# A change to a kernel

A Trainium2 kernel in Tile. Each change is traced through the code before it is run; then its result is given, and at the end why.

## The inputs

The reference program's inputs, by name, type and shape:

~~~text
x: float32 [4, 64, 64, 256]
L0_conv_in_w: float32 [256, 256]
L0_conv_in_b: float32 [256]
L0_conv_out_w: float32 [256, 256]
L0_conv_out_b: float32 [256]
L0_conv_off_w: float32 [256, 144]
L0_conv_off_b: float32 [144]
L0_conv_mask_w: float32 [256, 72]
L0_conv_mask_b: float32 [72]
L0_conv_dw_k: float32 [256, 1, 3, 3]
L0_conv_bn_g: float32 [256]
L0_conv_bn_b: float32 [256]
L0_conv_bn_m: float32 [256]
L0_conv_bn_v: float32 [256]
L1_attn_Wt: float32 [256, 32]
L1_attn_Wx: float32 [32, 256]
L1_attn_bh: float32 [32]
L1_attn_Wa: float32 [32, 1]
L1_attn_ba: float32 [1]
L1_ffn_attention_mask: float32 [8, 1, 1, 4096]
L1_ffn_wr: float32 [256, 1]
L1_ffn_br: float32 [1]
L1_ffn_w1: float32 [256, 1024]
L1_ffn_b1: float32 [1024]
L1_ffn_w2: float32 [1024, 256]
L1_ffn_b2: float32 [256]
~~~

## The kernel

This version passes the check below. Parts that the changes do not touch are left out, as marked.

~~~python
import functools
from contextlib import ExitStack, contextmanager
from types import SimpleNamespace
import concourse.bass as bass
import concourse.tile as tile
from concourse import mybir
from concourse._compat import with_exitstack
from concourse.masks import make_identity
F32 = mybir.dt.float32
R32 = mybir.dt.float32r
I32 = mybir.dt.int32
AF = mybir.ActivationFunctionType
ALU = mybir.AluOpType
AX = mybir.AxisListType
PSUM = bass.MemoryType.PSUM
P = 128
NB, H, W, C = 4, 64, 64, 256
L = H * W
NT = L // P
CC = C // P
G, K2 = 8, 9
GP = G * K2
CG = C // G
GH = G // CC
PITCH = 66
NPOS = (H + 4) * PITCH + 4
SLAB = 8
WIN = 5
QX, QY = 16, 8
WX, WY = QX + WIN - 1, QY + WIN - 1
HALF = WX // 2 * WY
RUN = ((WIN - 1) * WY + WIN) * G
SLOTS = 4
STEPS = 7 * (H // QY) * (W // QX) + 12
LEAD = 2
U = 32
QB = 512
NQ = L // QB
PVB = 8
KC = 128
REACH = 40.0
KH = 2048
FF = 1024
NSEL = L // 2 - 1
NSORT = L // 2
@with_exitstack
def layers_kernel(ctx: ExitStack, tc: tile.TileContext, a, out: bass.AP):
# ... lines 48 to 52 left out
    def scratch(name, shape, dtype=F32):
        return [nc.dram_tensor(f"{name}{n}", shape, dtype, kind="Internal").ap() for n in range(NB)]
# ... lines 55 to 58 left out
    band_d = [nc.dram_tensor(f"band{i}", [P, 2 * HALF * G], F32, kind="Internal").ap() for i in range(SLOTS)]
# ... lines 60 to 66 left out
    const = ctx.enter_context(tc.tile_pool(name="const", bufs=1))
    def load_const(pool, name, shape, src):
        t = pool.tile(shape, F32, name=name)
        nc.sync.dma_start(out=t, in_=src)
        return t
    def load_columns(pool, name, src):
        n = src.shape[0] // P
        return load_const(pool, name, [P, n, 1], src.rearrange("(k p o) -> p k o", p=P, o=1))
    def load_rows(pool, name, src):
        return load_const(pool, name, [P, src.shape[0]], src.partition_broadcast(P))
    ident = const.tile([P, P], F32, name="ident")
    make_identity(nc, ident)
    eps5 = const.tile([P, 1], F32, name="eps5")
    nc.vector.memset(eps5, 1e-5)
    one_c = const.tile([P, 1], F32, name="one_c")
    nc.vector.memset(one_c, 1.0)
    large = const.tile([P, NB], I32, name="large")
    wide = const.tile([1, NB], I32, name="wide")
    omax = const.tile([P, NB, NT], F32, name="omax")
    tmv = const.tile([P, NT, 2], F32, name="tmv")
    wr = load_rows(const, "wr", a["L1_ffn_wr"].rearrange("d o -> (d o)"))
    br = load_rows(const, "br", a["L1_ffn_br"])
    txy = const.tile([P, 2, GP], F32, name="txy")
    gi = const.tile([P, GP], F32, name="gi")
    with tc.tile_pool(name="iot", bufs=1) as iot:
        it = iot.tile([P, 3, GP], I32, name="it")
# ... lines 93 to 97 left out
    def inv_std(pool, var, n, tag):
        r = pool.tile([P, n], F32, tag=tag, name=tag)
        nc.scalar.activation(r, var, AF.Sqrt, bias=eps5)
        nc.vector.reciprocal(r, r)
        return r
    cb = ctx.enter_context(tc.tile_pool(name="cb", bufs=1))
# ... lines 104 to 106 left out
    wqk = cb.tile([P, CC, 4, U], F32, name="wqk")
    bqk = cb.tile([P, 1], F32, name="bqk")
    wa2 = cb.tile([P, 1], F32, name="wa2")
# ... lines 110 to 118 left out
    top = cb.tile([P, 1], F32, name="top")
    nshift = cb.tile([P, 1], F32, name="nshift")
# ... lines 121 to 124 left out
    sel = cb.tile([P, 2, P], F32, name="sel")
    csel = cb.tile([P, 2], F32, name="csel")
    with tc.tile_pool(name="selp", bufs=1) as sp, tc.tile_pool(name="ps_c", bufs=2, space=PSUM) as ps_c:
        wxr = load_const(sp, "wxr", [U, C], a["L1_attn_Wx"])
        for k in range(CC):
            px = ps_c.tile([P, U], F32, tag="pw", name="px")
# ... lines 131 to 134 left out
        ip = sp.tile([P, 2], I32, name="ip")
        fp = sp.tile([P, 2], F32, name="fp")
# ... lines 137 to 140 left out
        grp = sp.tile([P, 4], F32, name="grp")
        bit = sp.tile([P, P], I32, name="bit")
        bitf = sp.tile([P, P], F32, name="bitf")
        acc = sp.tile([P, P], F32, name="acc")
        for blk, (size, first, count) in enumerate(((5, 0, 4), (6, 20, 2))):
# ... lines 146 to 166 left out
            pc = ps_c.tile([P, 1], F32, tag="pw", name="pc")
# ... lines 168 to 174 left out
    below = cb.tile([P, P], F32, name="below")
# ... lines 176 to 179 left out
    ones = cb.tile([P, P], F32, name="ones")
    nc.vector.memset(ones, 1.0)
    tok = cb.tile([P, NT, 2], F32, name="tok")
    slotr = cb.tile([P, P], F32, name="slotr")
    spare = cb.tile([P, 1], F32, name="spare")
    part = cb.tile([P, 1], I32, name="part")
    nibble = cb.tile([P, 15], I32, name="nibble")
    nc.gpsimd.iota(nibble, pattern=[[1, 15]], base=1, channel_multiplier=0)
    with tc.tile_pool(name="iot2", bufs=1) as iot:
        it = iot.tile([P, NT], I32, name="it2")
# ... lines 190 to 192 left out
        it3 = iot.tile([P, P], I32, name="it3")
# ... lines 194 to 198 left out
    def rows(i):
        return slice(i * P, (i + 1) * P)
    S = SimpleNamespace(gather=True, hold=False, fills=None, left=0, tables=[], listing=True)
    @contextmanager
    def scope(*pools):
        with ExitStack() as st:
            for name, bufs, psum in pools:
                kw = {"space": PSUM} if psum else {}
                setattr(S, name, st.enter_context(tc.tile_pool(name=name, bufs=bufs, **kw)))
            yield
            for name, _, _ in pools:
                delattr(S, name)
    keep = tc.keep_in_program_order
    in_order = mybir.DependencyInfo(mybir.DependencyClass.Sync, mybir.DependencyReason.DATA)
    class Pinned:
        def __init__(self, engine):
            self.engine = engine
        def __getattr__(self, name):
            op = getattr(self.engine, name)
            return lambda *args, **kw: keep(op(*args, **kw))
    pinned = Pinned(nc.vector)
    def offsets_and_weights(images, slab):
# ... lines 221 to 223 left out
        inb2 = ca.tile([P, C], F32, name="inb2")
        inbl = ca.tile([P, C], F32, name="inbl")
        inside = ca.tile([P, PITCH + P + 1], F32, name="inside")
# ... lines 227 to 235 left out
        def by_offset(dst, both, masks):
            for o in range(2):
                nc.vector.tensor_copy(
                    dst[:, o * GP : (o + 1) * GP].rearrange("p (s g) -> p s g", g=G),
                    both.rearrange("p (g s o) -> p o s g", s=K2, o=2)[:, o],
                )
            nc.vector.tensor_copy(
                dst[:, 2 * GP :].rearrange("p (s g) -> p s g", g=G), masks.rearrange("p (g s) -> p s g", s=K2)
            )
        womr = S.a_ld.tile([P, CC, 3 * GP], F32, tag="xt", name="womr")
        nc.sync.dma_start(out=womr[:, :, : 2 * GP], in_=a["L0_conv_off_w"].rearrange("(k p) f -> p k f", p=P))
        nc.sync.dma_start(out=womr[:, :, 2 * GP :], in_=a["L0_conv_mask_w"].rearrange("(k p) f -> p k f", p=P))
        wom = ca.tile([P, CC, 3 * GP], F32, name="wom")
        for k in range(CC):
            by_offset(wom[:, k], womr[:, k, : 2 * GP], womr[:, k, 2 * GP :])
        ombr = S.a_ld.tile([P, 3 * GP], F32, tag="xt", name="ombr")
        nc.sync.dma_start(out=ombr[:, : 2 * GP], in_=a["L0_conv_off_b"].partition_broadcast(P))
        nc.sync.dma_start(out=ombr[:, 2 * GP :], in_=a["L0_conv_mask_b"].partition_broadcast(P))
        omb = ca.tile([P, 1, 3 * GP], F32, name="omb")
# ... lines 255 to 262 left out
        bnsh = ca.tile([P, CC], F32, name="bnsh")
        nc.vector.tensor_mul(bnsh, bns, bnm.rearrange("p k o -> p (k o)"))
        nc.vector.tensor_sub(bnsh, bnb.rearrange("p k o -> p (k o)"), bnsh)
        gavg = ca.tile([P, P // 8, 8], F32, name="gavg")
# ... lines 267 to 272 left out
        w5b = [ca.tile([P, slab, WIN, WY * G], F32, name=f"w5{i}") for i in range(2)]
        for w5 in w5b:
            nc.gpsimd.memset(w5, 0.0)
        diag = ca.tile([P, CC, K2, P], F32, name="diag")
# ... lines 277 to 279 left out
        def front(n):
            xn = S.a_xn.tile([P, CC, PITCH, PITCH], F32, tag="xn", name="xn")
# ... lines 282 to 286 left out
            st = S.a_sm.tile([P, CC, 8, 6], F32, tag="st", name="st")
            mv = S.a_sm.tile([P, CC, 2], F32, tag="mv", name="mv")
            gm = S.a_sm.tile([P, CC], F32, tag="gm", name="gm")
            gv = S.a_sm.tile([P, CC], F32, tag="gv", name="gv")
            gavgf = gavg.rearrange("p a b -> p (a b)")
            xts, ptfs, pgs = {}, {}, []
            def load(s):
                xts[s] = S.a_ld.tile([P, 4, C], F32, tag="xt", name="xt")
                nc.sync.dma_start(
                    out=xts[s], in_=x_d[n, s * 512 : (s + 1) * 512].rearrange("(t p) c -> p t c", p=P)
                )
            def turned(s):
# ... lines 299 to 303 left out
                for k in range(CC):
                    pt = S.a_t.tile([P, 4, P], F32, tag="pt", name="pt")
# ... lines 306 to 315 left out
            def counted(s):
                for k, ptf in enumerate(ptfs.pop(s)):
                    vec.bn_stats(st[:, k, s, :], ptf)
            def of_group(src):
                pgs.append(S.a_t.tile([P, CC], F32, tag="pt", name="pg"))
                pe.matmul(pgs[-1], gavgf, src, start=True, stop=True)
            def means():
                for k in range(CC):
                    vec.bn_aggr(mv[:, k, :], st[:, k].rearrange("p s f -> p (s f)"))
            def variances():
                vec.tensor_copy(gm, pgs[0])
                vec.tensor_sub(gv, mv[:, :, 0], gm)
                vec.tensor_mul(gv, gv, gv)
                vec.tensor_add(gv, gv, mv[:, :, 1])
            def normalised():
                gr = inv_std(S.a_sm, pgs[1], CC, "gr")
                vec.scalar_tensor_tensor(gm, gm, -1.0, gr, ALU.mult, ALU.mult)
                for k in range(CC):
                    inner = xn[:, k, 1 : 1 + H, 1 : 1 + W]
                    nc.scalar.activation(
                        inner, inner, AF.Identity, bias=gm[:, k : k + 1], scale=gr[:, k : k + 1]
                    )
# ... lines 338 to 349 left out
        for s, (one, two, three, four) in front(images[0]).items():
            for step in (one, three, two, four):
                step()
        def image(at):
# ... lines 354 to 356 left out
            def projection(s):
                for i in range(8 * s, 8 * s + 8 + s // 3):
# ... lines 359 to 361 left out
                    pm = S.a_m.tile([P, C], F32, tag="pm", name="pm")
# ... lines 363 to 369 left out
                    xt = S.a_ld.tile([P, C], F32, tag="xt1", name="xt1", bufs=3)
# ... lines 371 to 378 left out
            def pairs(i):
                q0 = LEAD + 2 * PITCH + i * P
                x2 = S.a_ld.tile([P, 2, C], F32, tag="x2", name="x2", bufs=3)
                nc.sync.dma_start(
                    out=x2.rearrange("p c e -> p (c e)"),
                    in_=bass.AP(xt_d[n].tensor, xt_d[n].offset + q0 * C, [[C, P], [1, 2 * C]]),
                )
                tb = S.a_ld.tile([P, G, 2, CG], F32, tag="tb", name="tb", bufs=2)
                nc.scalar.copy(tb.rearrange("p g c e -> p c g e"), x2.rearrange("p c (g e) -> p c g e", g=G))
                nc.scalar.dma_start(out=tabw[q0 : q0 + P], in_=tb.rearrange("p g c e -> p (g c e)"))
            x1s, raws = {}, {}
            def convolution(s):
                x1 = S.a_wk.tile([P, CC, slab * P], F32, tag="x1", name="x1")
                x1s[s] = x1
                r0 = 2 * slab * s
                for k in range(CC):
# ... lines 395 to 406 left out
                    for o in range(0, slab * P, 512):
                        pc = S.a_m.tile([P, 8, W], F32, tag="pm", name="pc")
# ... lines 409 to 418 left out
            def taps(s):
                x1 = x1s.pop(s)
                raw = S.a_wk.tile([P, slab, 3 * GP], F32, tag="raw", name="raw")
                for t in range(0, slab, 2):
                    po = S.a_m.tile([P, 2, 3 * GP], F32, tag="pm", name="po")
# ... lines 424 to 433 left out
                red = S.a_sm.tile([P, slab, G, 1], F32, tag="red", name="red")
# ... lines 435 to 439 left out
            def window(s):
# ... lines 441 to 448 left out
                hat = S.a_w1p.tile([P, 3, slab, 2 * GP], F32, tag="hat", name="hat")
# ... lines 450 to 460 left out
                for ey in range(3):
                    mxy = S.a_w1p.tile([P, 3, slab, GP], F32, tag="mxy", name="mxy")
# ... lines 463 to 481 left out
        after = {}
# ... lines 483 to 515 left out
    def positions(fl, vec):
        pp = S.ps_m.tile([P, 2, NT], F32, tag="pm", name="pp")
        nc.tensor.matmul(pp[:, 0, :], below, fl, start=True, stop=True)
        nc.tensor.matmul(pp[:, 1, :], ones, fl, start=True, stop=True)
        before = [S.two.tile([P, NT], F32, tag=f"bf{i}", name=f"bf{i}") for i in range(2)]
# ... lines 521 to 530 left out
    def list_tokens(n):
        fl = S.two.tile([P, NT], F32, tag="fl", name="fl")
# ... lines 533 to 538 left out
        pl = S.ps_m.tile([P, 2], F32, tag="pm", name="pl")
        for i in range(NT):
            if i % 2 == 0:
                oh = S.sb.tile([P, 2, P], F32, tag="oh", name="oh")
# ... lines 543 to 547 left out
        ls = S.two.tile([P, 2], F32, tag="ls", name="ls")
        nc.vector.tensor_copy(ls, pl)
        uf = S.smp.tile([P, 1], F32, tag="uf", name="uf")
# ... lines 551 to 554 left out
    def exact_rows(n, uf, out_rows):
        ui = S.smp.tile([P, 1], I32, tag="ui", name="ui")
        nc.vector.tensor_copy(ui, uf)
        rf = S.smp.tile([P, 1], F32, tag="rf", name="rf")
        nc.vector.tensor_scalar(rf, uf, float(L - 1), None, ALU.min)
        ri = S.smp.tile([P, 4], I32, tag="rii", name="rii")
# ... lines 561 to 565 left out
        hw = S.smp.tile([P, 2], F32, tag="hw", name="hw")
        nc.vector.tensor_copy(hw, ri[:, 2:4])
        rw = S.dn.tile([P, 3 * GP], F32, tag="rw", name="rw")
# ... lines 569 to 572 left out
        xr = S.sb.tile([P, C], F32, tag="xre", name="xre", bufs=1)
# ... lines 574 to 578 left out
        pos = S.dn.tile([P, 2, GP], F32, tag="pos", name="pos")
# ... lines 580 to 585 left out
        ti = S.dn.tile([P, 2, GP], I32, tag="tii", name="tii")
        fl = S.dn.tile([P, 2, GP], F32, tag="flo", name="flo")
        gt = S.dn.tile([P, 2, GP], F32, tag="gtt", name="gtt")
# ... lines 589 to 598 left out
        wg = S.dn.tile([P, GP, 2, 2], F32, tag="wg", name="wg")
# ... lines 600 to 604 left out
        so = S.dn.tile([P, G, CG], F32, tag="so", name="so")
        for g in range(G):
            ga = S.dn.tile([P, K2, 2, 2, CG], F32, tag="ga", name="ga")
# ... lines 608 to 627 left out
        pt = S.ps_m.tile([P, CC, P], F32, tag="pm", name="pso")
# ... lines 629 to 631 left out
        sT = S.dn.tile([P, CC, P], F32, tag="sT", name="sT")
        nc.vector.tensor_copy(sT, pt)
        yield True
        pm = S.ps_m.tile([P, C], F32, tag="pm", name="pme")
        for k in range(CC):
            nc.tensor.matmul(pm, sT[:, k, :], outw[:, k, :], start=(k == 0), stop=(k == CC - 1))
        tt = S.dn.tile([P, C], F32, tag="tte", name="tte")
        nc.vector.tensor_add(tt, xr, outb)
        nc.vector.tensor_add(tt, pm, tt)
        out_rows.append((ui, tt))
    def put_rows(n, ui, tt):
        nc.gpsimd.indirect_dma_start(
            out=t_d[n], out_offset=bass.IndirectOffsetOnAxis(ap=ui, axis=0), in_=tt, in_offset=None
        )
    def sample_image(n, deep=1):
        S.left = STEPS
        exact, single, held = [], None, {}
# ... lines 649 to 652 left out
        def at(i):
            ty, tx = divmod(i, W // QX)
            return slice(QY * ty, QY * (ty + 1)), slice(QX * tx, QX * (tx + 1)), QY * ty, QX * tx
        def weights(i):
            ys, xs, _, _ = at(i)
            slot = band_d[i % SLOTS]
            pitch = 2 * HALF * G
            nc.sync.dma_start(
                out=bass.AP(slot.tensor, slot.offset, [[QX * pitch + G, QY], [pitch + WY * G, QX], [1, RUN]]),
                in_=wc_d[n].rearrange("(y x) c -> y x c", x=W)[ys, xs],
            )
            for b in range(2):
                wq = held[i, "w", b] = S.dn.tile([P, HALF * G], F32, tag="wq", name="wq", bufs=3)
                nc.sync.dma_start(out=wq, in_=slot[:, b * HALF * G : (b + 1) * HALF * G])
        def places(i):
            ys, xs, y0, x0 = at(i)
            for b in range(2):
                xw = held[i, "x", b] = S.dn.tile([P, C], F32, tag="xw", name="xw", bufs=4)
                q0 = LEAD + y0 * PITCH + x0 - 1 + b * WX // 2
                nc.sync.dma_start(
                    out=xw[:HALF],
                    in_=bass.AP(xt_d[n].tensor, xt_d[n].offset + q0 * C, [[C, WX // 2], [PITCH * C, WY], [1, C]]),
                )
            xr = held[i, "r"] = S.dn.tile([P, C], F32, tag="xr", name="xr", bufs=2)
            nc.sync.dma_start(out=xr, in_=x_d[n].rearrange("(y x) c -> y x c", x=W)[ys, xs])
            keep(nc.gpsimd.tensor_add(xr, xr, outb))
        def turned(i, f, b):
            pt = S.ps_m.tile([P, 4, P], F32, tag="pm", name="ptq")
            wq = held[i, "w", b].rearrange("p (q g) -> p g q", g=G)
            for g in range(4):
                keep(nc.tensor.transpose(pt[:HALF, g, :], wq[:, 4 * f + g, :], ident))
            def drain():
                wt = held[i, "t", f, b] = S.dn.tile([P, 4 * P], F32, tag="wt", name="wt", bufs=4)
                keep(nc.vector.tensor_copy(wt[:HALF], pt[:HALF].rearrange("p g q -> p (g q)")))
            return drain
        def summed(i, f):
            pm = S.ps_m.tile([P, P], F32, tag="pm", name="pmq")
# ... lines 690 to 697 left out
            def drain():
                if f == 0:
                    held[i, "a"] = S.dn.tile([P, CC, P], F32, tag="ac", name="ac", bufs=2)
                keep(nc.vector.tensor_copy(held[i, "a"][:, f, :], pm))
            return drain
        def sent(i):
            po = S.ps_m.tile([P, C], F32, tag="pm", name="poq")
            ac = held.pop((i, "a"))
            for f in range(CC):
                keep(nc.tensor.matmul(po, ac[:, f, :], outw[:, f, :], start=(f == 0), stop=(f == CC - 1)))
            def drain():
                ys, xs, _, _ = at(i)
                xr = held.pop((i, "r"))
                keep(nc.vector.tensor_add(xr, po, xr))
                nc.sync.dma_start(out=t_d[n][:L].rearrange("(y x) c -> y x c", x=W)[ys, xs], in_=xr)
            return drain
# ... lines 714 to 722 left out
        drains = []
        def fill(op):
            drains.append(op[0](*op[1:]) if op else lambda: None)
        for k, op in enumerate(order):
# ... lines 727 to 750 left out
        S.left = 0
    def sample_any(n):
# ... lines 753 to 755 left out
        ):
            cur = S.two.tile([P, 1], F32, tag="cur", name="cur")
# ... lines 758 to 764 left out
    def normalise(v, mv):
        r = inv_std(S.two, mv[:, :, 1], NT, "lnr")
        for i in range(NT):
            nc.vector.tensor_scalar(
                v[:, i, :C], v[:, i, :C], mv[:, i, 0:1], r[:, i : i + 1], ALU.subtract, ALU.mult
            )
    def row_stats(mv, row, vec=nc.vector):
        st = S.sb.tile([P, 6], F32, tag="st", name="st2")
        vec.bn_stats(st, row)
        vec.bn_aggr(mv, st)
    def load_tokens(v, src):
        for s in range(8):
            nc.sync.dma_start(
                out=v[:, 4 * s : 4 * s + 4, :C],
                in_=src[s * 512 : (s + 1) * 512].rearrange("(t p) c -> p t c", p=P),
            )
    def transpose4(dst, src, vec=nc.vector):
        pt = S.ps_d.tile([P, CC, 512], F32, tag="d", name="ptt")
        for k in range(CC):
            for t in range(4):
                nc.tensor.transpose(pt[:, k, t * P : (t + 1) * P], src[:, t, k * P : (k + 1) * P], ident)
        vec.tensor_copy(dst, pt)
    def attention_prep(n, v, vec):
# ... lines 788 to 790 left out
        mv = S.two.tile([P, NT, 2], F32, tag="mv", name="mv1")
# ... lines 792 to 796 left out
        nm = S.two.tile([P, NT], F32, tag="lnm", name="lnm")
# ... lines 798 to 801 left out
        least = S.two.tile([P, 8], F32, tag="least", name="least")
        pqs, mms, pks = {}, {}, {}
        def units(s):
            vT = S.rp.tile([P, CC, 512], F32, tag="r", name="vT")
            transpose4(vT, v[:, 4 * s : 4 * s + 4, :], vec)
            pqs[s] = S.ps_n.tile([P, 512], F32, tag="n", name="pq")
            for k in range(CC):
                nc.tensor.matmul(
                    pqs[s], wqk[:, k].rearrange("p j u -> p (j u)"), vT[:, k, :],
                    start=(k == 0), stop=(k == CC - 1),
                )
        def below_zero(s):
            mms[s] = S.sb.tile([P, 512], F32, tag="mm", name="mm", bufs=1)
            vec.tensor_scalar(mms[s], pqs.pop(s), bqk, 0.0, ALU.add, ALU.min)
        def feature(pk, name):
            full = S.rp.tile([P, 2, 512], F32, tag="r", name=f"{name}l")
            high = S.rp.tile([P, 2, 512], F32, tag="r", name=f"{name}h")
            S.tables.append(nc.scalar.activation(full, pk, AF.Exp))
            S.tables.append(nc.scalar.activation(high.bitcast(R32), pk, AF.Exp))
            return full, high
        def put(five, six, t, o):
            for blk, dsts in enumerate((five, six)):
                for dst in dsts:
                    nc.scalar.dma_start(out=dst[:, o], in_=t[:, blk, :])
        def products(s):
            mm = mms.pop(s)
            for which, half in (("k", slice(2 * U, 4 * U)), ("q", slice(0, 2 * U))):
                pk = S.ps_d.tile([P, 2, 512], F32, tag="d", name="pk")
                for blk in range(2):
                    nc.tensor.matmul(pk[:, blk, :], sel[half, blk, :], mm[half], start=True, stop=True)
                pks[s, which] = pk
                fes[s, which] = feature(pk, which)
        k5, k6 = (d[n].rearrange("(h s) g c -> h (s g) c", h=3) for d in (k5_d, k6_d))
        q5, q6, n5, n6 = (d[n].rearrange("(h s) g c -> h (s g) c", h=2) for d in (q5_d, q6_d, n5_d, n6_d))
        def halves(s):
# ... lines 837 to 842 left out
            nl = S.rp.tile([P, 2, 512], F32, tag="r", name="nl")
            nh = S.rp.tile([P, 2, 512], F32, tag="r", name="nh")
# ... lines 845 to 851 left out
        def rests(s):
            o = slice(s * 512, (s + 1) * 512)
            put((k5[1],), (k6[1],), fes.pop((s, "k"))[0], o)
            put((q5[1],), (q6[1],), fes.pop((s, "q"))[0], o)
            put((n5[1],), (n6[1],), fes.pop((s, "n"))[0], o)
# ... lines 857 to 876 left out
        ls = S.two.tile([P, 1], F32, tag="lsm", name="lsm")
        vec.tensor_reduce(ls, least, AX.X, ALU.min)
        pl = S.ps_n.tile([1, P], F32, tag="n", name="plm")
        nc.tensor.matmul(pl, ls, ident, start=True, stop=True)
        lo = S.two.tile([1, 2], F32, tag="lo", name="lo")
# ... lines 882 to 886 left out
    def attention(n, v, beside):
        load = keep(nc.scalar.preload_act_table_set("natural_log_exp_and_others"))
        for ins in S.tables[-24:]:
            tc.add_manual_dep(load.ins, ins.ins.name, in_order, reason="table of functions")
        S.tables.clear()
        qs, ks = {}, {}
        def slot():
            return S.qp.tile([P, 512], F32, tag="q", name="qf")
        def queries(q, which, pair):
            o = slice(q * QB, (q + 1) * QB)
            for g in (2 * pair - 2, 2 * pair - 1):
                t = qs[q, which, g] = slot()
                if pair < 3:
                    for half in range(2):
                        nc.sync.dma_start(
                            out=t[2 * U * half : 2 * U * (half + 1)], in_=(q5_d, n5_d)[which][n][:, g, o]
                        )
                else:
                    nc.sync.dma_start(out=t, in_=(q6_d, n6_d)[which][n][:, g - 4, o])
        def keys(b):
# ... lines 907 to 909 left out
            kf = S.kp.tile([P, 8, KC], F32, tag="kf", name="kf")
# ... lines 911 to 920 left out
        def product(dst, b, which, g):
            moving = qs[b // NT, which, g].bitcast(R32)
            blocks = (g,) if g < 4 else (g, g + 2)
            for i, blk in enumerate(blocks):
                keep(nc.tensor.matmul(
                    dst, ks[b][:, blk, :].bitcast(R32), moving, start=(i == 0), stop=(i == len(blocks) - 1)
                ))
        def below_line(b, pair):
            d = S.ps_d.tile([P, 2, 512], F32, tag="d", name="d")
            for j in range(2):
                product(d[:, j, :], b, 0, 2 * pair - 2 + j)
            if pair == 3 and b % NT == NT - 1 and b + 1 < nb:
                for which, p in ((0, 3), (1, 1), (1, 2)):
                    queries(b // NT + 1, which, p)
            return d
        def above_line(b, pair, j):
            nn = S.ps_n.tile([P, 512], F32, tag="n", name="nn")
            product(nn, b, 1, 2 * pair - 2 + j)
            if pair == 3 and j == 1 and b % NT == NT - 1 and b + 1 < nb:
                queries(b // NT + 1, 1, 3)
            return nn
        def quotient(r, nn, j):
            keep(nc.vector.tensor_tensor(r[:, j, :], nn, r[:, j, :], ALU.mult))
        ets, acc, pend, due, rest, late = {}, {}, [], [], [], [0]
        def weigh(b):
            keep(nc.scalar.activation(ets[b], ets[b], AF.Exp))
            if b % PVB == PVB - 1:
                pend.extend((b - PVB + 1, j, h) for j in range(4) for h in range(4))
        def gather_values():
            if not pend:
                return
            b0, j, h = pend.pop(0)
            q, k0 = divmod(b0, NT)
            if h == 0:
                pv_t = S.ps_v.tile([P, C + 1], F32, tag="pv", name="pv")
                acc["pv"] = pv_t
            pv = acc["pv"]
            hp = PVB // 4
            for i in range(h * hp, (h + 1) * hp):
                keep(nc.tensor.matmul(
                    pv, ets[b0 + i][:, rows(j)], v[:, k0 + i, :], start=(i == 0), stop=(i == PVB - 1)
                ))
            if h == 3:
                due.append((q, k0, j, pv))
        def hand_over():
            if not due:
                if rest:
                    if len(rest) == late[0]:
                        late[0] -= 1
                    rest.pop(0)()
                return
            q, k0, j, pv = due.pop(0)
            if j == 0 and k0 == 0:
                ac_t = S.ap.tile([P, 4, C + 1], F32, tag="acv", name="acv")
                acc["sum"] = ac_t
            ac = acc["sum"]
            if k0 == 0:
                keep(nc.vector.tensor_copy(ac[:, j, :], pv))
            else:
                keep(nc.vector.tensor_add(ac[:, j, :], ac[:, j, :], pv))
            if k0 == NT - PVB:
                i = 4 * q + j
                tr = S.sb.tile([P, C], F32, tag="tr", name="tr", bufs=4)
                nc.sync.dma_start(out=tr, in_=t_d[n][rows(i)])
                t2 = S.sb.tile([P, C], F32, tag="tt", name="t2", bufs=4)
                def divide():
                    es = S.sb.tile([P, 1], F32, tag="es", name="es")
                    keep(nc.vector.reciprocal(es, ac[:, j, C:]))
                    keep(nc.vector.scalar_tensor_tensor(t2, ac[:, j, :C], es, tr, ALU.mult, ALU.add))
                    nc.sync.dma_start(out=t2_d[n][rows(i)], in_=t2)
                rest.insert(len(rest) - late[0], divide)
                rest.append(lambda: row_stats(tmv[:, i, :], t2, pinned))
                late[0] += 1
        nb = NQ * NT
# ... lines 995 to 998 left out
        second = 0.0
        rs, ds, ns = {}, {}, {}
        def emit(op, b):
            nonlocal second
            p = int(op[1]) if op[1:2].isdigit() else 0
            if op[0] == "D":
                ds[b, p] = below_line(b, p)
            elif op[0] == "N":
                ns[b, op] = above_line(b, p, "ab".index(op[2]))
            elif op[0] == "L":
                rs[b, p] = S.rp.tile([P, 2, 512], F32, tag="r", name="r")
                keep(nc.scalar.activation(rs[b, p], ds.pop((b, p)), AF.Ln))
            elif op[0] == "E":
                keep(nc.scalar.activation(rs[b, p], rs[b, p], AF.Exp, scale=-1.0))
            elif op[0] == "m":
                quotient(rs[b, p], ns.pop((b, "N" + op[1:])), "ab".index(op[2]))
            elif op == "s12":
                keep(nc.gpsimd.tensor_tensor(rs[b, 1], rs[b, 1], rs[b, 2], ALU.add))
            elif op == "s3a":
                keep(nc.gpsimd.tensor_tensor(rs[b, 1][:, 0], rs[b, 1][:, 0], rs[b, 3][:, 0], ALU.add))
            elif op == "s3b":
                keep(nc.vector.tensor_add(rs[b, 1][:, 1], rs[b, 1][:, 1], rs[b, 3][:, 1]))
            elif op == "sum":
                et = S.ep.tile([P, 512], F32, tag="et", name="et")
                keep(nc.vector.tensor_add(et, rs[b, 1][:, 0], rs[b, 1][:, 1]))
                ets[b] = et
            elif op == "W":
                weigh(b)
            elif op[0] == "V":
                gather_values()
            elif op == "out":
                hand_over()
            elif op == "side":
                emit("fill", b)
                for side in beside:
                    next(side, None)
            elif op == "fill":
                while S.fills:
                    S.fills.pop(0)()
            elif op == "again":
                second += max(S.left / max(nb - 6 - b, 1) - 1, 0)
                if second >= 1:
                    second = min(second - 1, 1)
                    emit("side", b)
        order = [
            [("L2", 0), ("L1", 0), ("E2", 0), ("E1", 0), ("L3", 0), ("E3", 0), ("W", 2)],
            [("N1a", 1), ("D2", 0), ("N1b", 1), ("Va", 3), ("N2a", 1), ("D1", 0), ("N2b", 1), ("N3a", 1), ("Vb", 3),
             ("D3", 0), ("N3b", 1), ("fill", 0)],
            [("m1a", 1), ("m1b", 1), ("m2a", 1), ("side", 0), ("s3b", 2), ("again", 1), ("m2b", 1), ("sum", 2),
             ("m3a", 1), ("m3b", 1), ("out", 3)],
            [("s12", 1), ("s3a", 1)],
        ]
        needs = {
            "L": ["D{p}"], "E": ["L{p}"], "m": ["E{p}", "N{p}{h}"], "s12": ["m1a", "m1b", "m2a", "m2b"],
            "s3a": ["s12", "m3a"], "s3b": ["s12", "m3b"], "sum": ["s3a", "s3b"], "W": ["sum"], "V": ["W"],
            "out": ["Vb"], "fill": ["side"],
        }
        rings = {
            "D": (2, lambda op, b: [("L" + op[1], b)]),
            "N": (2, lambda op, b: [("m" + op[1:], b)]),
            "L": (6, lambda op, b: [{"1": ("sum", b), "2": ("s12", b), "3": ("s3b", b)}[op[1]]]),
        }
        used = {k: [] for k in rings}
        lanes = [[] for _ in order]
        done = set()
        def ready(op, b):
            p = op[1:2]
            for need in needs.get(op, needs.get(op[0], [])):
                if (need.format(p=p, h=op[2:]), b) not in done:
                    return False
            if op == "Va" and b and ("out", b - 1) not in done:
                return False
            if op[0] in rings and len(used[op[0]]) >= rings[op[0]][0]:
                size, ends = rings[op[0]]
                return all(end in done for end in ends(*used[op[0]][-size]))
            return True
        S.fills = []
        for step in range(nb + 4):
            if step < nb and step % NT == NT // 2 and step // NT + 1 < NQ:
                queries(step // NT + 1, 0, 2)
                queries(step // NT + 1, 0, 1)
# ... lines 1080 to 1082 left out
            while True:
                went = False
                for lane in lanes:
                    while lane and ready(*lane[0]):
                        op, b = lane.pop(0)
                        emit(op, b)
                        done.add((op, b))
                        if op[0] in rings:
                            used[op[0]].append((op, b))
# ... lines 1092 to 1095 left out
        while pend or due or rest:
            hand_over()
            for _ in range(4):
                gather_values()
        emit("fill", nb)
        S.fills = None
        for side in beside:
            for _ in side:
                pass
    def attention_any(n):
        num = nc.values_load(wide[0:1, n : n + 1], min_val=0, max_val=2)
        with tc.If(num > 0), scope(
            ("one", 1, 0), ("two", 2, 0), ("sb", 2, 0), ("thp", 4, 0), ("ps_a", 1, 1), ("ps_d", 1, 1), ("ps_m", 2, 1)
        ):
            wt4 = S.one.tile([P, CC, 4, U], F32, name="wt4")
            wx4 = S.one.tile([P, CC, 4, U], F32, name="wx4")
            bh4 = S.one.tile([P, 1], F32, name="bh4")
            wa4 = S.one.tile([P, 1], F32, name="wa4")
# ... lines 1114 to 1119 left out
            wsel = S.one.tile([P, 8, U], F32, name="wsel")
            nc.gpsimd.memset(wsel, 1.0)
            for base, sign in ((0, 1), (U - 1, -1)):
                nc.gpsimd.affine_select(
                    out=wsel, in_=wsel, compare_op=ALU.is_ge, fill=0.0, base=base,
                    pattern=[[128 * sign, 8], [-U * sign, U]], channel_multiplier=sign,
                )
            nc.vector.tensor_scalar(wsel, wsel, wa4, None, ALU.mult)
            v = S.one.tile([P, NT, C], F32, name="va")
            load_tokens(v, t_d[n])
            mv = S.two.tile([P, NT, 2], F32, tag="mv", name="mva")
# ... lines 1131 to 1133 left out
            kT = S.one.tile([P, L], F32, name="kT")
            for s in range(8):
                vT = S.two.tile([P, CC, 512], F32, tag="vT", name="vTa")
                transpose4(vT, v[:, 4 * s : 4 * s + 4, :])
                pk = S.ps_m.tile([P, 512], F32, tag="pm", name="pka")
# ... lines 1139 to 1144 left out
            al = S.one.tile([P, L], F32, name="al")
            cur = S.one.tile([P, 1], F32, name="cura")
            nc.vector.tensor_copy(cur, part)
            with tc.For_i(0, NT, 1):
                ui = S.two.tile([P, 1], I32, tag="uia", name="uia")
                nc.vector.tensor_copy(ui, cur)
                nc.vector.tensor_scalar(cur, cur, float(P), None, ALU.add)
                tr = S.sb.tile([P, C], F32, tag="tra", name="tra")
# ... lines 1153 to 1155 left out
                m1 = S.two.tile([P, 2], F32, tag="m1", name="m1")
                row_stats(m1, tr)
                r1 = inv_std(S.two, m1[:, 1:2], 1, "r1")
                vq = S.sb.tile([P, C], F32, tag="vq", name="vq")
                nc.vector.tensor_scalar(vq, tr, m1[:, 0:1], r1, ALU.subtract, ALU.mult)
                pt = S.ps_m.tile([P, CC, P], F32, tag="pm", name="pta")
                for k in range(CC):
                    nc.tensor.transpose(pt[:, k, :], vq[:, rows(k)], ident)
                vqT = S.sb.tile([P, CC, P], F32, tag="vqT", name="vqT")
                nc.vector.tensor_copy(vqT, pt)
                pq = S.ps_m.tile([P, P], F32, tag="pm", name="pqa")
# ... lines 1167 to 1171 left out
                qb = S.sb.tile([P, U], F32, tag="qb", name="qb")
# ... lines 1173 to 1176 left out
                mx = S.sb.tile([P, 8], F32, tag="mx", name="mx")
                for h in range(L // KH):
                    pa = [S.ps_a.tile([P, 512], F32, tag=f"pa{c}", name=f"pa{c}") for c in range(4)]
                    for s in range(8):
                        for cg in range(4):
                            q = 8 * cg + s
                            th = S.thp.tile([P, KH], F32, tag="th", name="th")
# ... lines 1184 to 1197 left out
                nm = S.sb.tile([P, 1], F32, tag="nm", name="nm")
                nc.vector.tensor_reduce(nm, mx, AX.X, ALU.max, negate=True)
                es = S.sb.tile([P, 1], F32, tag="es", name="esa")
                nc.scalar.activation(al, al, AF.Exp, bias=nm, accum_out=es)
                nc.vector.reciprocal(es, es)
                pv = S.ps_a.tile([P, C], F32, tag="pa0", name="pva")
                for b in range(8):
                    pt = S.ps_m.tile([P, 4, P], F32, tag="pm", name="pe")
                    for c in range(4):
                        nc.tensor.transpose(pt[:, c, :], al[:, rows(4 * b + c)], ident)
                    eT = S.sb.tile([P, 4, P], F32, tag="eT", name="eT")
# ... lines 1209 to 1214 left out
                t2 = S.sb.tile([P, C], F32, tag="t2a", name="t2a")
# ... lines 1216 to 1222 left out
    def kth_largest(wa, vec):
        junk = S.one.tile([P, 15, NT], F32, name="kjunk")
        def total(part, n):
            pc = S.ps_m.tile([P, n], F32, tag="pm", name="pcn")
            nc.tensor.matmul(pc, ones, part, start=True, stop=True)
            return pc
        part = S.two.tile([P, 15], F32, tag="kp", name="kpart")
        vec.tensor_scalar(junk[:, 0, :], wa, 0.0, None, ALU.is_ge, ALU.add, accum_out=part[:, 0:1])
        sg = S.one.tile([P, 3], F32, name="ksg")
# ... lines 1232 to 1234 left out
        x = S.one.tile([P, 1, NT], F32, name="kx")
        vec.tensor_scalar(x[:, 0, :], wa, sg[:, 2:3], None, ALU.mult)
        th = S.one.tile([P, 1], I32, name="kth")
        vec.memset(th, 0)
        for shift in range(28, -1, -4):
            m = 7 if shift == 28 else 15
            cand = S.two.tile([P, 15, 1], I32, tag="kc", name="kcand")
# ... lines 1242 to 1246 left out
            part = S.two.tile([P, 15], F32, tag="kp", name="kpart")
            vec.tensor_reduce(part[:, :m], junk[:, :m], AX.X, ALU.add)
            fl = S.two.tile([P, 15], F32, tag="kf", name="kflag")
            dg = S.two.tile([P, 1], F32, tag="kd", name="kdigit")
# ... lines 1251 to 1253 left out
            di = S.two.tile([P, 1], I32, tag="ki", name="kdi")
# ... lines 1255 to 1257 left out
        res = S.one.tile([P, 1], F32, name="kres")
        vec.tensor_scalar(res, th.bitcast(F32), sg[:, 2:3], None, ALU.mult)
        return res
    def feed_forward(n, vec):
        v = S.one.tile([P, NT, C + 4], F32, tag="big", name="v2")
# ... lines 1263 to 1267 left out
        tdot = S.one.tile([P, NT], F32, name="tdot")
        for i in range(NT):
            pr = S.sb.tile([P, C], F32, tag="tte", name="pr")
# ... lines 1271 to 1274 left out
        nm = S.one.tile([P, NT], F32, name="nmf")
        vec.scalar_tensor_tensor(nm, tmv[:, :, 0], -1.0, r, ALU.mult, ALU.mult)
        sw = S.one.tile([P, 1], F32, name="sumwr")
        vec.tensor_reduce(sw, wr, AX.X, ALU.add)
        wa = S.one.tile([P, NT], F32, name="wa")
        part2 = S.one.tile([P, NT], F32, name="part2")
# ... lines 1281 to 1283 left out
        r1 = S.one.tile([P, NT], F32, name="r1f")
# ... lines 1285 to 1288 left out
        gt = S.one.tile([P, NT], F32, name="gtf")
        eq = S.one.tile([P, NT], F32, name="eqf")
        cg = S.one.tile([P, 1], F32, name="cgf")
        vec.tensor_scalar(gt, wa, th, None, ALU.is_gt, ALU.add, accum_out=cg)
        vec.tensor_scalar(eq, wa, th, None, ALU.is_equal)
        pg = S.ps_m.tile([P, 1], F32, tag="pm", name="pgt")
        nc.tensor.matmul(pg, ones, cg, start=True, stop=True)
        need = S.one.tile([P, 1], F32, name="need")
# ... lines 1297 to 1301 left out
        other = S.one.tile([P, NT], F32, name="otherf")
# ... lines 1303 to 1306 left out
        ri = S.one.tile([P, NT], I32, name="rif")
# ... lines 1308 to 1318 left out
        for i in range(NT):
            if i % 2 == 0:
                base = S.sb.tile([P, 2, C], F32, tag="base", name="base", bufs=3)
# ... lines 1322 to 1329 left out
        big = S.one.tile([P, NT * (C + 4)], F32, tag="big", name="big")
        nh, nx, nv = FF // P * 512, 4 * (C + 4), 4 * C
        hT = big[:, :nh].rearrange("p (f q) -> p f q", q=512)
        held = {}
        def chunk(s):
# ... lines 1335 to 1341 left out
            for ins in put:
                tc.add_manual_dep(get.ins, ins.name, in_order, reason="rows in order")
            si = S.two.tile([P, 4], I32, tag="si", name="si")
# ... lines 1345 to 1349 left out
            xT = S.row.tile([P, CC, 512], F32, tag="vT", name="xT")
# ... lines 1351 to 1359 left out
        for s in range(NSORT // 512):
            xs, vs, si, xT = held.pop(s)
            for f in range(FF // P):
                ph = S.ps_m.tile([P, 512], F32, tag="pm", name="ph")
# ... lines 1364 to 1367 left out
            for t in range(4):
                py = S.ps_m.tile([P, C], F32, tag="pm", name="py")
# ... lines 1370 to 1384 left out
    with scope(("one", 1, 0)):
        edge = 2 * (PITCH + 1) * C
        zm = S.one.tile([P, 2 * HALF * G], F32, name="zm")
# ... lines 1388 to 1395 left out
        for slot in band_d:
            nc.scalar.dma_start(out=slot, in_=zm)
    with scope(
        ("a_one", 1, 0), ("a_xn", 2, 0), ("a_ld", 2, 0), ("a_wk", 2, 0), ("a_w1p", 1, 0), ("a_sm", 2, 0),
        ("smp", 2, 0), ("two", 2, 0), ("sb", 2, 0), ("dn", 1, 0), ("a_t", 2, 1), ("a_m", 3, 1), ("ps_m", 3, 1),
    ):
        slabs = NT * 2 // SLAB
        S.listing = S.gather = False
        first = sample_image(0, 3)
        for at, i in enumerate(offsets_and_weights(range(NB), SLAB // 2)):
            if i == slabs + 1:
                S.listing = S.gather = True
            for _ in range((2, 2, 2, 1, 1)[at % 5] if i < slabs else (2, 2, 2, 2, 1)[at % 5]):
                next(first, None)
        for _ in first:
            pass
    sample_any(0)
    for n in range(NB):
        with scope(("att", 1, 0), ("smp", 2, 0), ("dn", 1, 0)):
            v = S.att.tile([P, NT, C + 1], F32, name="v")
            sampling = sample_image(n + 1) if n + 1 < NB else iter(())
            S.gather, S.hold = False, True
            with scope(
                ("one", 1, 0), ("two", 2, 0), ("sb", 2, 0), ("row", 2, 0), ("rp", 11, 0),
                ("ps_d", 2, 1), ("ps_n", 1, 1), ("ps_m", 3, 1),
            ):
                main = feed_forward(n - 1, pinned) if n else iter(())
                prep = attention_prep(n, v, pinned)
                if n:
# ... lines 1425 to 1427 left out
                    )
                else:
                    turns = "o" * 10 + "s" + "os" * 24
                for turn in turns:
# ... lines 1432 to 1436 left out
            with scope(
                ("two", 2, 0), ("sb", 2, 0), ("ep", 2 * PVB + 1, 0), ("rp", 6, 0), ("ap", 1, 0), ("qp", 16, 0), ("kp", 4, 0),
# ... lines 1439 to 1442 left out
        if n + 1 < NB:
            sample_any(n + 1)
    with scope(("one", 1, 0), ("two", 2, 0), ("sb", 3, 0), ("row", 2, 0), ("ps_d", 2, 1), ("ps_m", 4, 1)):
        for _ in feed_forward(NB - 1, nc.vector):
            pass
_INS = [
# ... lines 1449 to 1454 left out
_OUTS = [((NB, H, W, C), "float32")]
def kernel(**inputs):
# ... lines 1457 to 1463 left out
    for name in _INS:
        v = _np.ascontiguousarray(inputs[name])
        arrays[f"in_{name}_dram"] = v
        args[name] = nc.dram_tensor(
            f"in_{name}_dram", v.shape, _mybir.dt.from_np(v.dtype), kind="ExternalInput"
        ).ap()
    outs = []
    for i, (shape, dtype) in enumerate(_OUTS):
        dt = _mybir.dt.from_np(_np.dtype(dtype))
        outs.append(nc.dram_tensor(f"out_{i}_dram", shape, dt, kind="ExternalOutput").ap())
# ... lines 1474 to 1478 left out
~~~

## The check

Each version is built for the chip and then run in the instruction-level simulator with its race detector on. The run must end, and the outputs must be finite and agree with the reference within bounds. A version can fail by a data race, a semaphore race, a deadlock, NaN or inf, wrong values, a read of memory that it has not written, or a refusal by the build. The simulator fills memory that was never written with NaN and refuses most reads of bytes that still belong to an earlier tile. Tile gives a tile its slot at its first write; tiles of one tag take their slots in the order in which the code first writes them, while other ready work may be reordered; a deadlock over slots is found when the kernel is built. The race detector takes semaphore waits and drains, with what follows from them, as order. Queue order serves between TensorE's matmuls and transposes, except in the row-tile case below; on another engine it does not order a compute instruction's write after an earlier compute instruction's read, whatever the distance. It also counts as data races, when nothing orders them, two engines on one PSUM bank and 32-partition quadrant, reads included; two matmuls from different row tiles of one tiling mode into one bank and quadrant; and two Pool instructions in which different Q7 cores both read or both write the same 16 partitions, the cores being counted from each operand's start partition. A wait on an engine's compute instruction covers its earlier compute instructions. Most reads of SBUF or PSUM bytes last written under another tensor's name are refused, padding included.

## Change 1, to the kernel above

~~~diff
--- before.py
+++ after.py
@@ -980,9 +980,9 @@
                 keep(nc.vector.tensor_add(ac[:, j, :], ac[:, j, :], pv))
             if k0 == NT - PVB:
                 i = 4 * q + j
-                tr = S.sb.tile([P, C], F32, tag="tr", name="tr", bufs=4)
+                tr = S.sb.tile([P, C], F32, tag="tr", name="tr", bufs=3)
                 nc.sync.dma_start(out=tr, in_=t_d[n][rows(i)])
-                t2 = S.sb.tile([P, C], F32, tag="tt", name="t2", bufs=4)
+                t2 = S.sb.tile([P, C], F32, tag="tt", name="t2", bufs=3)
                 def divide():
                     es = S.sb.tile([P, 1], F32, tag="es", name="es")
                     keep(nc.vector.reciprocal(es, ac[:, j, C:]))
@@ -1006,18 +1006,21 @@
             elif op[0] == "N":
                 ns[b, op] = above_line(b, p, "ab".index(op[2]))
             elif op[0] == "L":
-                rs[b, p] = S.rp.tile([P, 2, 512], F32, tag="r", name="r")
+                if p == 2:
+                    rs[b] = S.rp.tile([P, 4, 512], F32, tag="rr", name="rr", bufs=3)
+                    rs[b, 1], rs[b, 2] = rs[b][:, 0:2], rs[b][:, 2:4]
+                elif p == 3:
+                    rs[b, 3] = S.rp.tile([P, 2, 512], F32, tag="r", name="r", bufs=2)
                 keep(nc.scalar.activation(rs[b, p], ds.pop((b, p)), AF.Ln))
             elif op[0] == "E":
-                keep(nc.scalar.activation(rs[b, p], rs[b, p], AF.Exp, scale=-1.0))
+                r = rs[b, 3] if p == 3 else rs[b]
+                keep(nc.scalar.activation(r, r, AF.Exp, scale=-1.0))
             elif op[0] == "m":
                 quotient(rs[b, p], ns.pop((b, "N" + op[1:])), "ab".index(op[2]))
             elif op == "s12":
                 keep(nc.gpsimd.tensor_tensor(rs[b, 1], rs[b, 1], rs[b, 2], ALU.add))
-            elif op == "s3a":
-                keep(nc.gpsimd.tensor_tensor(rs[b, 1][:, 0], rs[b, 1][:, 0], rs[b, 3][:, 0], ALU.add))
-            elif op == "s3b":
-                keep(nc.vector.tensor_add(rs[b, 1][:, 1], rs[b, 1][:, 1], rs[b, 3][:, 1]))
+            elif op == "s3":
+                keep(nc.gpsimd.tensor_tensor(rs[b, 1], rs[b, 1], rs[b, 3], ALU.add))
             elif op == "sum":
                 et = S.ep.tile([P, 512], F32, tag="et", name="et")
                 keep(nc.vector.tensor_add(et, rs[b, 1][:, 0], rs[b, 1][:, 1]))
@@ -1041,36 +1044,39 @@
                     second = min(second - 1, 1)
                     emit("side", b)
         order = [
-            [("L2", 0), ("L1", 0), ("E2", 0), ("E1", 0), ("L3", 0), ("E3", 0), ("W", 2)],
+            [("L2", 0), ("L1", 0), ("E", 0), ("L3", 0), ("W", 2), ("E3", 0)],
             [("N1a", 1), ("D2", 0), ("N1b", 1), ("Va", 3), ("N2a", 1), ("D1", 0), ("N2b", 1), ("N3a", 1), ("Vb", 3),
              ("D3", 0), ("N3b", 1), ("fill", 0)],
-            [("m1a", 1), ("m1b", 1), ("m2a", 1), ("side", 0), ("s3b", 2), ("again", 1), ("m2b", 1), ("sum", 2),
+            [("m1a", 1), ("m1b", 1), ("m2a", 1), ("side", 0), ("again", 1), ("m2b", 1), ("sum", 2),
              ("m3a", 1), ("m3b", 1), ("out", 3)],
-            [("s12", 1), ("s3a", 1)],
+            [("s12", 1), ("s3", 1)],
         ]
         needs = {
-            "L": ["D{p}"], "E": ["L{p}"], "m": ["E{p}", "N{p}{h}"], "s12": ["m1a", "m1b", "m2a", "m2b"],
-            "s3a": ["s12", "m3a"], "s3b": ["s12", "m3b"], "sum": ["s3a", "s3b"], "W": ["sum"], "V": ["W"],
-            "out": ["Vb"], "fill": ["side"],
+            "L": ["D{p}"], "E": ["L1", "L2"], "E3": ["L3"], "m1": ["E", "N1{h}"], "m2": ["E", "N2{h}"],
+            "m3": ["E3", "N3{h}"], "s12": ["m1a", "m1b", "m2a", "m2b"], "s3": ["s12", "m3a", "m3b"], "sum": ["s3"],
+            "W": ["sum"], "V": ["W"], "out": ["Vb"], "fill": ["side"],
         }
         rings = {
             "D": (2, lambda op, b: [("L" + op[1], b)]),
             "N": (2, lambda op, b: [("m" + op[1:], b)]),
-            "L": (6, lambda op, b: [{"1": ("sum", b), "2": ("s12", b), "3": ("s3b", b)}[op[1]]]),
+            "L2": (3, lambda op, b: [("sum", b)]),
+            "L3": (2, lambda op, b: [("s3", b)]),
         }
         used = {k: [] for k in rings}
         lanes = [[] for _ in order]
         done = set()
+        def ring(op):
+            return op if op in rings else op[0]
         def ready(op, b):
             p = op[1:2]
-            for need in needs.get(op, needs.get(op[0], [])):
+            for need in needs.get(op) or needs.get(op[:2]) or needs.get(op[0], []):
                 if (need.format(p=p, h=op[2:]), b) not in done:
                     return False
             if op == "Va" and b and ("out", b - 1) not in done:
                 return False
-            if op[0] in rings and len(used[op[0]]) >= rings[op[0]][0]:
-                size, ends = rings[op[0]]
-                return all(end in done for end in ends(*used[op[0]][-size]))
+            if ring(op) in rings and len(used[ring(op)]) >= rings[ring(op)][0]:
+                size, ends = rings[ring(op)]
+                return all(end in done for end in ends(*used[ring(op)][-size]))
             return True
         S.fills = []
         for step in range(nb + 4):
@@ -1087,8 +1093,8 @@
                         op, b = lane.pop(0)
                         emit(op, b)
                         done.add((op, b))
-                        if op[0] in rings:
-                            used[op[0]].append((op, b))
+                        if ring(op) in rings:
+                            used[ring(op)].append((op, b))
                         went = True
                 if not went:
                     break
@@ -1435,7 +1441,7 @@
                         pass
             S.gather, S.hold = True, False
             with scope(
-                ("two", 2, 0), ("sb", 2, 0), ("ep", 2 * PVB + 1, 0), ("rp", 6, 0), ("ap", 1, 0), ("qp", 16, 0), ("kp", 4, 0),
+                ("two", 2, 0), ("sb", 2, 0), ("ep", 2 * PVB + 1, 0), ("rp", 1, 0), ("ap", 1, 0), ("qp", 16, 0), ("kp", 4, 0),
                 ("ps_d", 2, 1), ("ps_n", 2, 1), ("ps_v", 1, 1), ("ps_m", 1, 1),
             ):
                 attention(n, v, [sampling])
~~~

### Trace

1. Hunks in the diff's order.
 - `hand_over`: tags `tr` and `tt` of `sb` go from `bufs=4` to `bufs=3`.
 - `emit`: bands 1 and 2 become two views of one `[P, 4, 512]` tile (tag `rr`, 3 slots). Band 3 has tag `r` with 2 slots. E1 and E2 merge into `E`. `s3a` (Pool) and `s3b` (Vector) merge into `s3` on Pool.
 - `order`, `needs`, `rings`, `ring`, `ready`: new names, a new position for W, and rings L2 and L3 in place of L.
 - Emission loop: `used` is keyed by `ring(op)`.
 - Scope: `rp` default goes from 6 to 1.

2. Name lookups in `needs`. `L2` falls through to `"L"` and gives `D2`. `E` gives L1, L2. `E3` gives L3. `m1a` goes to `"m1"` and gives E, N1a. `s12` and `s3` match directly. `side` tries `"side"`, `"si"`, `"s"` and gets an empty list. `Va` reaches `"V"` and gives W. In `emit`, `E` has `"".isdigit()` false, so p = 0 and `r = rs[b]`; `E3` takes `rs[b, 3]`. `L1` has no ring, since `"L"` is no longer a key. All names resolve.

3. Does the lane loop get stuck? The lines that fill the lanes are left out; the offsets are read as step minus offset.
 - Step 0: D2 and D1 go, D3 waits for L2. L2, L1 and E go, then D3, L3, E3.
 - Step 1: N1a(0), D2(1), N1b(0); m1a, m1b; N2a, D1(1), N2b; m2a, m2b; s12(0). Then N3a, D3(1), N3b; m3a, m3b (E3(0) is done); s3(0).
 - Step 2: L3(2) asks for s3(0), which is done. W(0) asks for sum(0), which follows m2b(1) in the same step, and E3(2) comes after W(0). m3a(1) needs only E3(1).
 - Step 3: L2(3) asks for sum(0), done in step 2. L3(3) asks for s3(1), done in step 2.
 - Tail: sum(nb-1) falls in step nb+1 and out(nb-1) in step nb+2, inside `range(nb + 4)`.
 The emission proceeds on every trip.

4. Do the ring sizes match the slots? `rr` has 3 slots; its first write is L2(b), and its last access is sum(b-3). Ring L2 demands that sum be emitted. `r` has 2 slots; its last reader is s3(b-2), and ring L3 demands it. Both slot waits point at earlier instructions. Closed.

5. Are all bytes written before `E` reads the 4x512 tile? L2 writes `[:, 2:4]` and L1 writes `[:, 0:2]`, under the same tile, before E. `sum` reads the two halves of band 1 after s3. Nothing unwritten is read.

6. Operand legality. `s3` reads and writes SBUF only, so Pool may run it; the Trainium skill forbids Pool PSUM operands and there are none. `s12` then `s3` on Pool both use `rs[b, 1]` from partition 0, all 128 partitions, so each Q7 core meets its own 16 partitions. Tile tracks the dependences as well. The ACT instruction over 2048 elements per partition is below the SBUF free-dim maximum. No objection here.

7. Space. `rp` goes from 6 x 4096 = 24576 to 3 x 8192 + 2 x 4096 = 32768 bytes, while `tr` and `tt` give back 2 x 1024. Net growth is 6144 bytes. The pools contain tiles in left-out lines, so the total cannot be formed; no finding rests on it.

8. `tr` with 3 slots. The DMA that first writes `tr` for j = 3 needs the slot of j = 0. Its reader is `scalar_tensor_tensor` in `divide` for j = 0. Whether that comes early enough depends on `rest`, so the queue is run by hand next.

9. `hand_over` in the group with `k0 == NT - PVB` = 24. `pend` receives 16 entries per 8 blocks; Va and Vb take two per step, so one due appears every two steps (four gathers). `out` runs once per step, and takes a due first, otherwise one entry of `rest`.
 - out 1: due j=0; `rest` = [div0, st0], late = 1.
 - out 2: len 2 differs from late 1; div0 popped. `rest` = [st0].
 - out 3: due j=1; insert at 1 - 1 = 0: [div1, st0, st1], late = 2.
 - out 4: div1 popped.
 - out 5: [div2, st0, st1, st2], late = 3. out 6: div2 popped.
 - out 7: [div3, st0, st1, st2, st3], late = 4. out 8: len 5 differs from 4; div3 popped.
 - out 9 is the due with k0 = 0 of the next query block; out 10 has len 4 == late 4, and only then st0 goes.
 Starting the gathers at Vb instead of Va shifts the phase but keeps one due per two steps, so the order is the same. For `tr`, div0 precedes the j = 3 DMA, so step 8 closes.

10. `t2` with 3 slots, in the same run. t2 of j is first written in `divide`: `keep(nc.vector.scalar_tensor_tensor(t2, ...))`. Its last reader besides the output DMA is `row_stats(tmv[:, i, :], t2, pinned)`, whose `vec.bn_stats(st, row)` goes through `Pinned`, hence `keep`. The first writes are t2(0), t2(1), t2(2) in slots 0, 1, 2. div3 then needs a fourth slot, which exists only once every accessor of some earlier t2 is finished. The earliest candidate is t2(0), read by st0.

11. Can st0 run before div3? Both are Vector instructions under `keep_in_program_order`, and step 9 puts div3 ahead of st0, st1, st2. Could an unpinned path free t2(0)? Its accessors are the write in div0, the DMA to `t2_d`, and the bn_stats in st0; the last cannot be skipped. Could another pool serve? `tag="tt"` is set to `bufs=3` explicitly. So div3 waits for st0 to release a slot, and st0 is held behind div3 on the same engine. With four slots all four t2 of a group fit until the stats start, which is exactly the depth that `late` builds. This is a cycle, met at q = 0, j = 3 of the first image.

12. Weighing. The lane, ring and view changes trace through cleanly. The reduced `tt` ring closes a cycle that does not depend on timing: three live t2 tiles whose stats are queued after the fourth divide. Space growth is an unmeasurable second possibility. The forecast is a deadlock over slots, found when the kernel is built.

Verdict before the run: it deadlocks (chance of passing: 4 in 100).

### Result

The version deadlocked.

~~~text
DeadlockException: Deadlock detected!
Tile ga_11972 (needed by I-11975, InstDMACopy from kernel.py::610) is waiting for a slot of tag 'ga' (without tag= or offset=, a tile's tag is its name) of pool 'dn' (bufs=1); all of that tag's slots are held by ga_11004.
Tile qf_13157 (needed by I-13158, InstDMACopy from kernel.py::905) is waiting for a slot of tag 'q' of pool 'qp' (bufs=16); all of that tag's slots are held by qf_10943, qf_10945, qf_10947, qf_10950, qf_10953, qf_10956, qf_11030, qf_11032, qf_12081, qf_12084, qf_12087, qf_12090, qf_9893, qf_9896, qf_9899, qf_9902.
Tile wq_11783 (needed by I-11784, InstDMACopy from kernel.py::666) is waiting for a slot of tag 'wq' (without tag= or offset=, a tile's tag is its name) of pool 'dn' (bufs=3); all of that tag's slots are held by wq_11295, wq_11297, wq_11781.
Tile tr_13735 (needed by I-13736, InstDMACopy from kernel.py::984) is waiting for a slot of tag 'tr' (without tag= or offset=, a tile's tag is its name) of pool 'sb' (bufs=3); all of that tag's slots are held by tr_11673, tr_13461, tr_13596.
Tile xr_12203 (needed by I-12204, InstDMACopy from kernel.py::677) is waiting for a slot of tag 'xr' (without tag= or offset=, a tile's tag is its name) of pool 'dn' (bufs=2); all of that tag's slots are held by xr_11221, xr_11713.
Tile xw_12670 (needed by I-12671, InstDMACopy from kernel.py::672) is waiting for a slot of tag 'xw' (without tag= or offset=, a tile's tag is its name) of pool 'dn' (bufs=4); all of that tag's slots are held by xw_11709, xw_11711, xw_12199, xw_12201.
Tile t2_11675 (needed by I-11744, InstTensorScalarPtr from kernel.py::989) is waiting for a slot of tag 'tt' of pool 'sb' (bufs=3); all of that tag's slots are held by t2_11253, t2_11397, t2_11540.
Tile nn_11769 (needed by I-11770, InstMatmult from kernel.py::925) is waiting for a slot of tag 'n' of pool 'ps_n' (bufs=2); all of that tag's slots are held by nn_11756, nn_11761.
[cut]
~~~

## Trying a fix

Steps 10 and 11 name this cycle: t2_11675 is the fourth quotient, and t2_11253, t2_11397 and t2_11540 await statistics pinned behind it. `tt` needs its fourth slot back; `tr`, whose reader is `divide` alone, can give one up so the space total stays put.

~~~diff
--- before.py
+++ after.py
@@ -981,7 +981,7 @@
             if k0 == NT - PVB:
                 i = 4 * q + j
-                tr = S.sb.tile([P, C], F32, tag="tr", name="tr", bufs=3)
+                tr = S.sb.tile([P, C], F32, tag="tr", name="tr", bufs=2)
                 nc.sync.dma_start(out=tr, in_=t_d[n][rows(i)])
-                t2 = S.sb.tile([P, C], F32, tag="tt", name="t2", bufs=3)
+                t2 = S.sb.tile([P, C], F32, tag="tt", name="t2", bufs=4)
                 def divide():
                     es = S.sb.tile([P, 1], F32, tag="es", name="es")
~~~

Four `t2` tiles can live until the statistics start, so the fourth divide no longer waits for st0. With two `tr` slots the load for j waits only for the divide of j - 2, which needs neither that load nor a later one, also in the closing loop. The two tags together keep 6144 bytes. The 6144-byte growth over the passing kernel remains. Chance of passing: 72 in 100.

The patched version passed the check.

The run confirms that the build gets past the slot wait and that the check passes with this space total; the patched version was not run on a chip. The patch cures the fault for the check. It gives up the cut of `tt` and leaves one `tr` load fewer to overlap. No run tested `bufs=2` on `tr` alone, nor whether it was needed. `hand_over` could instead emit a waiting `row_stats` in the same call, ahead of the fourth divide.

## Why change 1 failed

The deciding rule comes from the code and the message: a slot is freed only after the last use of its tile, and `keep` here holds the fourth divide and the statistics emitted behind it, on one engine, in program order. A divide that waits for a slot therefore cannot be served by statistics emitted behind it. Before the change, `bufs=4` on `tt` held all four quotients until the statistics began.

On a chip. The build stops while the instructions are being ordered, so no program exists and nothing reaches a chip.

The trace in hindsight. Steps 9 to 11 decided it. Step 3 is false in "m3a(1) needs only E3(1)": `"m3": ["E3", "N3{h}"]` also asks for N3a(1), which is emitted in that step, so its conclusion stands. Step 3 also rested on the left-out lines that fill the lanes. Step 11's "q = 0, j = 3 of the first image" is not named by the message. Step 7's doubt about space is settled: the patched version has the same 6144-byte net growth and builds. Step 9's "div0 precedes the j = 3 DMA" is false for the last query block of an image: with the lanes as step 3 reads them, most of the gathers of its last 8 blocks (`k0` = 24) fall in `while pend or due or rest:`, which makes one `hand_over` call per four gathers, so all four `tr` loads are emitted before div0. The clearing of `tr` still stands, since those loads are not under `keep` and the patched version passes with two slots; div3 is ahead of st0 there too.

To carry over. When a change shrinks a tag's slots in a kernel that defers some readers, run the deferral queue by hand and count the tiles written before the first deferred reader, if writer and reader are pinned to program order on one engine.
